# A change to a kernel

A Trainium2 kernel in raw Bass. Each change is traced through the code before it is run; then its result is given, and at the end why.

## The inputs

From the reference program:

~~~python
kernel_name = 'mk_decoder_postln_d1_seqx_r4_f8de18'
~~~

The reference program's inputs, by name, type and shape:

~~~text
x: float32 [8, 256, 256]
ctx_1024: float32 [8, 256, 256]
L0_attn_qkv_w: float32 [256, 768]
L0_attn_c1: float32 []
L0_attn_c2: float32 []
L0_attn_conv1_w: float32 [4, 1, 3]
L0_attn_gn_g: float32 [4]
L0_attn_gn_b: float32 [4]
L0_attn_conv2_w: float32 [1, 4, 3]
L0_attn_conv2_b: float32 [1]
L0_attn_ch_w1: float32 [256, 64]
L0_attn_ch_b1: float32 [64]
L0_attn_ch_w2: float32 [64, 256]
L0_attn_ch_b2: float32 [256]
L0_attn_proj_w: float32 [256, 256]
L0_attn_proj_b: float32 [256]
L0_xattn_Wq: float32 [256, 256]
L0_xattn_Wk: float32 [256, 256]
L0_xattn_Wv: float32 [256, 256]
L0_xattn_Wo: float32 [256, 256]
L0_xattn_W1: float32 [256, 256]
L0_xattn_b1: float32 [256]
L0_xattn_W2: float32 [256, 256]
L0_xattn_b2: float32 [256]
L0_xattn_ln1_g: float32 [256]
L0_xattn_ln1_b: float32 [256]
L0_xattn_ln2_g: float32 [256]
L0_xattn_ln2_b: float32 [256]
L0_ffn_in_proj_w: float32 [768, 256]
L0_ffn_in_proj_b: float32 [768]
L0_ffn_out_proj_w: float32 [256, 256]
L0_ffn_out_proj_b: float32 [256]
L0_ffn_ln1_g: float32 [256]
L0_ffn_ln1_b: float32 [256]
L0_ffn_ln2_g: float32 [256]
L0_ffn_ln2_b: float32 [256]
L0_ffn_w_group: float32 [256, 4]
L0_ffn_b_group: float32 [4]
L0_ffn_w_expert: float32 [4, 256, 2]
L0_ffn_b_expert: float32 [4, 2]
L0_ffn_w1: float32 [8, 256, 512]
L0_ffn_b1: float32 [8, 512]
L0_ffn_w2: float32 [8, 512, 256]
L0_ffn_b2: float32 [8, 256]
~~~

## The kernel

This version passes the check below. Parts that the changes do not touch are left out, as marked.

~~~python
from contextlib import ExitStack
import concourse.bass as bass
from concourse import mybir
F32 = mybir.dt.float32
F32R = mybir.dt.float32r
I32 = mybir.dt.int32
BF16 = mybir.dt.bfloat16
ALU = mybir.AluOpType
ACT = mybir.ActivationFunctionType
AX = mybir.AxisListType
P = 128
B, S, D = 8, 256, 256
T = S // P
C = D // P
NT = B * T
H, HD = 16, 16
HC = H // C
HBIAS = 11
G, EPG = 4, 2
E = G * EPG
F = 512
FC = F // P
CH4 = 4
R = D // 4
EPS = 1e-5
PAIRS = B // 2
TILES = NT + E - 1
ROW = 2 * D
QUADS = H // 4
UNITS = (H // 2) * T
W_PROJ, W_K, W_K2, W_V, W_Q, W_Q2, W_O, W_1, W_2, W_KB, W_KB2, W_QB, W_QB2, W_VB, W_OB = range(15)
WEIGHTS = W_OB + 1
DW_LOADS = WEIGHTS + 2 * (2 * C - 1)
ORDER = (W_K, W_K2, W_V, W_PROJ, W_Q, W_Q2, W_O, W_1, W_2, W_KB, W_KB2, W_QB, W_QB2, W_VB, W_OB)
MM = ALU.mult
AD = ALU.add
SU = ALU.subtract
def build(nc, I, out):
    dram = {}
    def scratch(name, shape, dt=F32):
        t = nc.dram_tensor(name, shape, dt, kind="Internal").ap()
        dram[name] = t
        return t
# ... lines 44 to 46 left out
    with outer:
        def sbo(name, shape, dt=F32):
            return outer.enter_context(nc.sbuf_tensor(name, shape, dt))
# ... lines 50 to 56 left out
        bank = [outer.enter_context(nc.psum_tensor(f"bank{i}", [P, 512], F32)) for i in range(4)]
        pW = [outer.enter_context(nc.psum_tensor(f"wide{i}", [P, 1024], F32)) for i in range(2)]
        for wide in pW:
            bank += [wide[:, 0:512], wide[:, 512:1024]]
        pT, pD, pS = bank[0:2], bank[2:4], bank[4:8]
# ... lines 62 to 64 left out
        def sbd(name, shape, dt=F32):
            return dense.enter_context(nc.sbuf_tensor(name, shape, dt))
        dw = sbd("dw", [P, WEIGHTS, C, D])
        ahead = {"cin": [sbd(f"cin{l}", [P, T, D]) for l in range(2)], "x": [sbd(f"x{l}", [P, T, D]) for l in range(2)],
                 "pos": sbd("pos", [P, T, D]), "rows": sbd("rows", [P, 11, D]), "brow": sbd("brow", [P, 12]),
                 "hb": sbd("hb", [P, HBIAS]),
                 "wr": sbd("wr", [P, C, 12])}
        own = []
        def sem(name):
            own.append(nc.alloc_semaphore(name=name))
            return own[-1]
        def next_stage():
            nc.clear_and_free_semaphores(list(own))
            own.clear()
            nc.all_engine_barrier()
        gate_stage(nc, I, sem, ident, nhalf, stat, xsum, chan, wtok, dw, ahead, pT, pD, pS, vT_d)
        next_stage()
        attention_stage(nc, I, sem, ident, nhalf, chan, wtok, logit, dw, w1, b2, ahead, pT, pD, pW,
                        vT_d, xc_d)
        next_stage()
# ... lines 85 to 87 left out
def halves(t):
    return t[:, :, :].rearrange("p a b -> p (a b)")
def plain(pe, out, left, right, start=True, stop=True):
    n = len(left)
    last = None
    for c in range(n):
        last = pe.matmul(out, left[c], right[c], start=(start and c == 0), stop=(stop and c == n - 1))
    return last
def product(pe, out, left, right, start=True, stop=True):
    n = len(left)
    last = None
    for c in range(n):
        (lh, ll), (rh, rl) = left[c], right[c]
        pe.matmul(out, lh, rh, start=(start and c == 0), stop=False)
        pe.matmul(out, lh, rl, start=False, stop=False)
        last = pe.matmul(out, ll, rh, start=False, stop=(stop and c == n - 1))
    return last
class Chain:
    def __init__(self, eng, semaphore, per=0, i=0, base=0):
        self.eng, self.sem, self.per, self.i, self.base, self.n = eng, semaphore, per, i, base, 0
    def __call__(self, ins):
        self.n += 1
        ins.then_inc(self.sem, 1)
        self.eng.wait_ge(self.sem, self.i * self.per + self.base + self.n)
def gate_stage(nc, I, sem, ident, nhalf, stat, xsum, chan, wtok, dw, ahead, pT, pD, pS, vT_d):
    with ExitStack() as ctx:
        def sb(name, shape, dt=F32):
            return ctx.enter_context(nc.sbuf_tensor("g_" + name, shape, dt))
# ... lines 116 to 145 left out
        def sems(names):
            return (sem("g_" + n) for n in names.split())
# ... lines 148 to 159 left out
        STAT_STEPS = 8
# ... lines 161 to 194 left out
        SMALL = 16 * 10
        @block.gpsimd
        def _(pool):
# ... lines 198 to 202 left out
            pool.wait_ge(mask0, 5)
            pool.affine_select(out=ident[:, :], in_=ident[:, :], compare_op=ALU.not_equal, fill=1.0, base=0,
                               pattern=[[-1, P]], channel_multiplier=1).then_inc(masks, 1)
            pm = pairm[:, :].rearrange("p (g c) -> p g c", c=2)
            pool.affine_select(out=pm, in_=pm, compare_op=ALU.is_ge, fill=0.0, base=0,
                               pattern=[[-2, 16], [0, 2]], channel_multiplier=1).then_inc(masks, 1)
            for m in (selb, selq):
                pool.affine_select(out=m[:, :], in_=m[:, :], compare_op=ALU.is_ge, fill=0.0, base=0,
                                   pattern=[[-CH4, B]], channel_multiplier=1).then_inc(masks, 1)
            pool.wait_ge(masks, 4)
            pool.affine_select(out=pm, in_=pm, compare_op=ALU.is_ge, fill=0.0, base=1,
                               pattern=[[2, 16], [0, 2]], channel_multiplier=-1).then_inc(masks, 1)
            for m in (selb, selq):
                pool.affine_select(out=m[:, :], in_=m[:, :], compare_op=ALU.is_ge, fill=0.0, base=CH4 - 1,
                                   pattern=[[CH4, B]], channel_multiplier=-1).then_inc(masks, 1)
            pool.wait_ge(var_ok, 1)
# ... lines 219 to 227 left out
            def turn(i, l):
                pe.wait_ge(x_in[l], 16 * (i + 1))
                pe.wait_ge(x_lo[l], i + 1)
                for c in range(C):
                    for t in range(T):
                        last = pe.transpose(pX[l][:, c * S + t * P:c * S + (t + 1) * P],
                                            x[l][:, t, c * P:(c + 1) * P], ident[:, :])
                last.then_inc(x_tr[l], 1)
# ... lines 236 to 294 left out
            def split_hi(i, l):
                act.wait_ge(x_tr[l], i + 2)
                act.wait_ge(v_mm[l], i + 1)
                act.activation(halves(xh[l]), pX[l][:, :], ACT.Copy).then_inc(x_hi[l], 1)
            def keep_v(i, l):
                act.wait_ge(v_mm[l], i + 2)
                act.wait_ge(v_out[l], 16 * i + 1)
                act.activation(halves(vT[l]), pS[l][:, :], ACT.Copy).then_inc(v_sb[l], 1)
                act.wait_ge(v_sb[l], i + 2)
                act.dma_start(vT_d[bass.ds(2 * i + l, 1), :, :].rearrange("b p n -> p (b n)"),
                              halves(vT[l])).then_inc(v_out[l], 16)
# ... lines 306 to 322 left out
        def _(dve):
# ... lines 324 to 329 left out
            def split_lo(i, l):
                dve.wait_ge(x_hi[l], i + 1)
                dve.wait_ge(v_mm[l], i + 1)
                dve.tensor_reduce(xsum[:, :, bass.ds(2 * i + l, 1)].rearrange("p c o -> p (c o)"),
                                  pX[l][:, :].rearrange("p (c s) -> p c s", c=C), AX.X, AD).then_inc(x_sum, 1)
                dve.tensor_tensor(halves(xl[l]), pX[l][:, :], halves(xh[l]).bitcast(F32), SU).then_inc(x_lo[l], 1)
# ... lines 336 to 386 left out
            for ch in range(CH4):
                last = dve.tensor_copy(arep[:, :, :, ch:ch + 1].rearrange("p t b o -> p t (b o)"),
                                       t16[3][:, :].rearrange("p (b t) -> p t b", t=T))
                last.then_inc(arep_ok, 1) if ch == CH4 - 1 else None
            step(dve.memset(apad[:, :], 0.0))
            step(dve.memset(hpad[:, :], 0.0))
# ... lines 393 to 424 left out
            last.then_inc(ch_in, 1)
            dve.wait_ge(ch_ex, 1)
            step(dve.tensor_scalar(halves(ze[2]), halves(ze[1]), 1.0, None, AD))
            step(dve.reciprocal(halves(chan), halves(ze[2])))
            dve.wait_ge(y_mm, 1)
            dve.tensor_scalar(a8[0][:, :], pT[1][0:B, 0:S], gw["cb"][:, 0:1], None, AD).then_inc(sg_in, 1)
            dve.wait_ge(sg_ex, 1)
            step(dve.tensor_scalar(a8[2][:, :], a8[1][:, :], 1.0, None, AD))
            step(dve.reciprocal(a8[3][:, :], a8[2][:, :]))
            dve.tensor_reduce(c8[0][:, :], a8[3][:, :], AX.X, ALU.max, negate=True).then_inc(sm_in, 1)
            dve.wait_ge(sm_ex, 1)
            step(dve.reciprocal(c8[2][:, :], c8[1][:, :]))
            dve.tensor_scalar(a8[6][:, :], a8[4][:, :], c8[2][:, 0:1], None, MM).then_inc(wt_ok, 1)
            dve.wait_ge(wt_tr, 1)
            step(dve.tensor_copy(wtok[:, :, :].rearrange("p t b -> p (t b)"), pS[1][:, 0:T * B]))
R_PROJ, R_B2, R_BV, R_BO, R_XG1, R_XB1, R_XG2, R_XB2, R_FG1, R_FB1, R_FB2, R_FG2 = range(12)
QK_ROWS = HD
QKM_ROWS = QK_ROWS + 1
SLOTS, GROUP = 4, 32
HALVES = 2
HB = HC // HALVES
FIRST, MIDDLE, LAST, TAIL = 16, 27, 10, 4
ROUNDS = (H // 4) * T
SWAP = ROUNDS
END = 2 * ROUNDS
AT_PE = {
    "own": {0: 5.25, 1: 9.75, 2: 12.85, 3: 14.1, 4: 16, 5: 5.5},
    "tail": {0: 1, 2: 2},
    "middle": {0: 4, 2: 4.25, 3: 4.5, 6: 6, 8: 6.5, 9: 6.75, 11: 8, 12: 8.25, 16: 15.6, 18: 16.2, 19: 16.3, 21: 16.4, 22: 16.5},
    "last": {0: 4, 2: 4.25, 3: 4.5, 6: 8, 8: 12.7},
    "first": {0: 5.3, 2: 5.6, 3: 6.5, 4: 6.8, 5: 7.5, 6: 8.5, 7: 9.8, 10: 15.6, 12: 16.5, 13: 16.6},
}
AT_ACT = {
    "own": {0: 5.25, 1: 9},
    "tail": {},
    "middle": {1: 4, 7: 6, 10: 6.5, 17: 15.6, 20: 16.2, 21: 16.3, 23: 16.4, 24: 16.5},
    "last": {1: 4, 7: 8},
    "first": {1: 5.3, 3: 5.6, 4: 6.5, 5: 7.5, 11: 15.6, 14: 16.5, 15: 16.6},
}
AT_DVE = {
    "own": {2: 10, 3: 13, 4: 16.95, 5: 8.7},
    "tail": {1: 1, 3: 2},
    "middle": {4: 4, 5: 5.5, 13: 8.5, 14: 9, 15: 11},
    "last": {4: 4, 5: 5.5, 9: 12.7},
    "first": {8: 8.5, 9: 11},
}
AT_POOL = {
    "own": {},
    "tail": {},
    "middle": {4: 0, 5: 2.5, 13: 4.25, 14: 16.7, 15: 16.95},
    "last": {4: 8.7},
    "first": {0: 4.75, 8: 8.7, 9: 16.95},
}
AT_SP = {
    "own": {0: 1.5, 1: 11},
    "tail": {},
    "middle": {4: 0, 26: 16.45},
    "last": {5: 8.95},
    "first": {},
}
FILL_TAIL, FILL_AO = 2, 2
FILL_SECOND = ({1: 1, 2: 1, 3: 3}, {3: 3})
class Events:
    def __init__(self, semaphore, n, unit=1):
        self.s, self.n, self.unit = semaphore, n, unit
    def at(self, i, k):
        return (i * self.n + (k + 1)) * self.unit + 1
def opened(eng, *lanes):
    for lane in lanes:
        for e in lane:
            eng.sem_inc(e.s, 1)
def attention_stage(nc, I, sem, ident, nhalf, chan, wtok, logit, dw, w1, b2, ahead, pT, pD, pW,
                    vT_d, xc_d):
    with ExitStack() as ctx:
        def sb(name, shape, dt=F32):
            return ctx.enter_context(nc.sbuf_tensor("a_" + name, shape, dt))
        def both(name, shape, dt=F32):
            return [sb(f"{name}{l}", shape, dt) for l in range(2)]
        cin, x, pos, rows, brow, hb, wr = (ahead[n] for n in "cin x pos rows brow hb wr".split())
        Q, K = both("Q", [P, SLOTS, S]), both("K", [P, SLOTS, S])
        Ex = both("E", [P, T, 4, S])
        va = both("va", [P, T, H, 2 * HD])
        cu = sb("cu", [P, QUADS, S])
        nmax = both("nmax", [P, T, H])
        mrow = sb("mrow", [HC, HALVES, S])
        rsum = both("rsum", [P, T, H])
        x1, x2, x4, q, ao = (both(n, [P, T, D]) for n in "x1 x2 x4 q ao".split())
# ... lines 512 to 515 left out
        def one(name):
            return sem("a_" + name)
        def lane(name, n, unit=1):
            return [Events(sem(f"a_{name}{l}"), n, unit) for l in range(2)]
        def lanes(names, n):
            return [lane(name, n) for name in names.split()]
# ... lines 522 to 539 left out
        block = ctx.enter_context(nc.Block())
        def walk(eng, at, attention, own, tail, first, middle, last):
            def beside(*parts):
                steps = sorted((at[kind][n], k, n) for k, (kind, _, _) in enumerate(parts) for n in at[kind])
                def call(p):
                    for where, k, n in steps:
                        if int(where) == p:
                            parts[k][1](*parts[k][2], n)
                return call
            def behind(i, l, a):
                return (("own", own, (i, l, a)),
                        ("tail", tail, (i, 0, a) if l == 1 else (i, 1, 0) if a == 1 else (i - 1, 1, 1)))
            def pair(i, more):
                attention(i, 1, 0, beside(*behind(i, 1, 0), ("middle", middle, (i, 0))))
                attention(i, 0, 1, beside(*behind(i, 0, 1), ("middle", middle, (i, 1))))
                if more:
                    attention(i, 1, 1, beside(*behind(i, 1, 1), ("last", last, (i, 0)), ("first", first, (i + 1, 0))))
                    attention(i + 1, 0, 0, beside(*behind(i + 1, 0, 0), ("last", last, (i, 1)), ("first", first, (i + 1, 1))))
                else:
                    attention(i, 1, 1, beside(*behind(i, 1, 1), ("last", last, (i, 0))))
            for n in range(FIRST):
                if n in at["first"]:
                    first(0, 0, n)
            attention(0, 0, 0, beside(("own", own, (0, 0, 0)), ("first", first, (0, 1))))
            for i in range(PAIRS):
                pair(i, i < PAIRS - 1)
            for n in range(TAIL):
                if n in at["tail"]:
                    tail(PAIRS - 1, 1, 1, n)
            for n in range(LAST):
                if n in at["last"]:
                    last(PAIRS - 1, 1, n)
        def tok(t):
            return slice(t * P, (t + 1) * P)
        def number(l, a):
            return (a * 2 + l) * ROUNDS
        def goes_on(i):
            return i < PAIRS - 1
        def group(g, n):
            return slice(GROUP * g, GROUP * g + n)
        @block.sync
        def _(sp):
            opened(sp, cin_in, x_in, vT_in, x4_w, x5_w, *max_r)
            def load_cin(i, l):
                sp.dma_start(cin[l][:, :, :], I["ctx"][2 * i + l:2 * i + l + 1, :, :].rearrange(
                    "b (t p) d -> p (b t) d", p=P)).then_inc(cin_in[l].s, 16)
            def load_x(i, l):
                sp.dma_start(x[l][:, :, :], I["x"][2 * i + l:2 * i + l + 1, :, :].rearrange(
                    "b (t p) d -> p (b t) d", p=P)).then_inc(x_in[l].s, 16)
            def load_v(i, l):
                sp.dma_start(halves(vT[l]), vT_d[2 * i + l:2 * i + l + 1, :, :].rearrange("b p n -> p (b n)")
                             ).then_inc(vT_in[l].s, 16)
            def own(i, l, a, h):
                sp.wait_ge(mx_hi[l].s, mx_hi[l].at(i, 2 * a + h))
                sp.dma_start(Q[l][QK_ROWS:P:GROUP, h * 2:h * 2 + 2, :], mrow[:, h, :]).then_inc(max_r[h][l].s, 16)
            def attention(i, l, a, beside):
                for p in range(END + 1):
                    beside(p)
            def tail(i, l, a, n):
                pass
            def first(i, l, n):
                pass
            def middle(i, l, n):
                if n == 4 and goes_on(i):
                    sp.wait_ge(tr_cin[l].s, tr_cin[l].at(i, 0))
                    load_cin(i + 1, l)
                    sp.wait_ge(p_rd[l].s, p_rd[l].at(i, 0))
                    load_x(i + 1, l)
                    sp.wait_ge(hi_v[l].s, hi_v[l].at(i, 0))
                    load_v(i + 1, l)
                elif n == 26:
                    sp.wait_ge(x4f_ok[l].s, x4f_ok[l].at(i, 0))
                    sp.dma_start(xc_d[(2 * i + l) * S:(2 * i + l + 1) * S, D:ROW].rearrange("(t p) d -> p t d", p=P),
                                 x1[l][:, :, :]).then_inc(x4_w[l].s, 16)
            def last(i, l, n):
                if n == 5:
                    sp.wait_ge(ln1[l].s, ln1[l].at(i, 1))
                    sp.dma_start(xc_d[(2 * i + l) * S:(2 * i + l + 1) * S, 0:D].rearrange("(t p) d -> p t d", p=P),
                                 x2[l][:, :, :]).then_inc(x5_w[l].s, 16)
# ... lines 619 to 623 left out
            sp.dma_start(b2[:, :, :], I["b2"].partition_broadcast(P)).then_inc(w1_in, 16)
            walk(sp, AT_SP, attention, own, tail, first, middle, last)
            sp.wait_ge(w1_in, 32)
            for l in range(2):
# ... lines 628 to 630 left out
        def _(pool):
            opened(pool, cin_ok, xb_ok, rs_ok, q_ok, x1b_ok, x2b_ok, x4b_ok, x4f_ok)
            ones = Chain(pool, ones_ok)
            def set_ones(l):
                ones(pool.memset(va[l][:, :, :, :], 1.0))
            def row(r):
                return rows[:, r, :].unsqueeze(1).to_broadcast([P, T, D])
            def full(t):
                return t[:, :, :]
            def power(i, l, k):
                pool.wait_ge(var_ok[l].s, var_ok[l].at(i, k))
                pool.tensor_tensor(rstd[l][:, :], var[l][:, :], nhalf[:, 0:T], ALU.pow).then_inc(rs_ok[l].s, 1)
            def attention(i, l, a, beside):
                for p in range(END + 1):
                    beside(p)
            def own(i, l, a, n):
                pass
            def tail(i, l, a, n):
                pass
            def first(i, l, n):
                if n == 0:
                    pool.wait_ge(cin_in[l].s, cin_in[l].at(i, 0))
# ... lines 653 to 660 left out
                elif n == 9:
# ... lines 662 to 665 left out
                    pool.tensor_tensor(full(x4[l]), full(x1[l]), row(R_XB2), AD).then_inc(x1b_ok[l].s, 1)
            def middle(i, l, n):
                if n == 4:
                    power(i, l, 1)
                elif n == 5:
                    pool.wait_ge(ln1[l].s, ln1[l].at(i, 0))
                    pool.tensor_tensor(full(q[l]), full(x2[l]), row(R_B2), AD).then_inc(x2b_ok[l].s, 1)
                elif n == 13:
                    power(i, l, 2)
                elif n == 14:
                    power(i, l, 3)
                elif n == 15:
                    pool.wait_ge(ln3[l].s, ln3[l].at(i, 0))
                    pool.tensor_tensor(full(q[l]), full(x4[l]), row(R_BO), AD).then_inc(x4b_ok[l].s, 1)
                    pool.tensor_tensor(full(x1[l]), full(x4[l]), row(R_FB2), AD).then_inc(x4f_ok[l].s, 1)
            def last(i, l, n):
                if n == 4:
                    power(i, l, 4)
            walk(pool, AT_POOL, attention, own, tail, first, middle, last)
        @block.tensor
        def _(pe):
            opened(pe, tr_cin, tr_q, tr_x4, mm_p, mm_w1, mm_w2, mm_r, tr_ao, tr_x2, mm_o, mm_k, mm_v, mm_q, cx_tr, mx_tr)
            for e in (s1, s2, av):
                pe.sem_inc(e.s, 1)
            def turn(bank, src, done):
                for c in range(C):
                    for t in range(T):
                        last = pe.transpose(bank[:, c * S + t * P:c * S + (t + 1) * P],
                                            src[:, t, c * P:(c + 1) * P], ident[:, :])
                last.then_inc(done.s, 1)
            def warm(bank, n):
                for _ in range(n):
                    pe.matmul(bank[:, 0:S], ident[:, :], dw[:, W_K, 0, :], start=True, stop=True)
            def fill(bank, n):
                for _ in range(n):
                    pe.matmul(bank[:, 0:P], ident[:, :], dw[:, W_K, 0, 0:P], start=True, stop=True)
            def residual(l, bank):
                pe.matmul(bank[:, :], ident[:, :], halves(q[l]), start=True, stop=False)
            def by_token(l, src, w, bank, t, start=True):
                return plain(pe, bank[:, t * D:(t + 1) * D], [src[l][:, c, tok(t)] for c in range(C)],
                             [dw[:, w, c, :] for c in range(C)], start, start or t == T - 1)
            def by_feature(l, w, bank, m):
                return plain(pe, bank[:, m * S:(m + 1) * S], [dw[:, w, c, tok(m)] for c in range(C)],
                             [th[l][:, c, :] for c in range(C)])
            def heads(l, w, bank, done):
                for m in range(2):
                    last = by_feature(l, w, bank, m)
                last.then_inc(done[l].s, 1)
            def spare(l, a):
                return (pT, pD)[a][l]
            def values(i, l, a, g):
                pe.wait_ge(ex.s, ex.at(i, number(l, a) + 2 * g + 1))
                bank = (pT, pD)[g % 2][l]
                if g >= 2:
                    pe.wait_ge(cu_ok[l].s, cu_ok[l].at(i, a * QUADS + g - 2))
                elif g == 0:
                    pe.wait_ge(mx_hi[l].s, mx_hi[l].at(i, 2 * a + HALVES - 1))
                    if a == 0:
                        pe.wait_ge(v_sb[l].s, v_sb[l].at(i, 0))
                    else:
                        pe.wait_ge(va_b[l].s, va_b[l].at(i, 0))
                elif a == 0:
                    pe.wait_ge(qh_ok[l].s, qh_ok[l].at(i, 1))
                else:
                    pe.wait_ge(va_b[l].s, va_b[l].at(i, 0))
                for kt in range(T):
                    for h in range(4):
                        last = pe.matmul(bank[32 * h:32 * h + 32, 0:S], va[l][:, kt, HC * (h // 2) + 2 * g + h % 2, :],
                                         Ex[g % 2][:, kt, h, :], start=(kt == 0), stop=(kt == T - 1))
                last.then_inc(av.s, 1)
            def scores(r, left, right, rows, l, done):
                jj, t = divmod(r, T)
                for e in range(2):
                    for c in range(C):
                        part_ = group(2 * (jj % 2) + c, rows)
                        s = 2 * (jj // 2) + e
                        last = pe.matmul(pW[r % 2][:, c * 512 + e * S:c * 512 + (e + 1) * S], left[l][part_, s, tok(t)],
                                         right[l][part_, s, :], start=True, stop=True)
                last.then_inc(done.s, 1)
            def attention(i, l, a, beside):
                beside(0)
                for r in range(ROUNDS):
# ... lines 748 to 752 left out
                    if r < 2:
                        pe.wait_ge(ex.s, ex.at(i, max(n - 2, -1)))
                    else:
                        pe.wait_ge(mx.s, mx.at(i, n - 2))
                    scores(r, Q, K, QK_ROWS, l, s1)
                    beside(1 + r)
                for r in range(ROUNDS):
# ... lines 760 to 763 left out
                    if r < 2:
                        pe.wait_ge(mx.s, mx.at(i, n + ROUNDS - 2))
                    else:
                        pe.wait_ge(ex.s, ex.at(i, n - 2))
                    scores(r, K, Q, QKM_ROWS, l, s2)
                    if l == a and r in FILL_SECOND[a]:
                        if a == 1:
                            pe.wait_ge(va_b[l].s, va_b[l].at(i, 0))
                        fill(pD[l], FILL_SECOND[a][r])
                    beside(1 + SWAP + r)
            def own(i, l, a, n):
                if n < HALVES:
                    turn_maxima(i, l, a, n)
                elif n == 5:
                    if a == 1:
                        by_token(l, th, W_VB, pD[l], 0)
                        by_token(l, th, W_VB, pD[l], 1).then_inc(mm_v[l].s, 1)
                else:
                    values(i, l, a, n - HALVES)
            def turn_maxima(i, l, a, h):
                pe.wait_ge(mx.s, mx.at(i, number(l, a) + (h + 1) * (ROUNDS // HALVES) - 1))
                if h > 0:
                    pe.wait_ge(mx_hi[l].s, mx_hi[l].at(i, 2 * a + h - 1))
                else:
                    pe.wait_ge(qh_ok[l].s, qh_ok[l].at(i, 2 * a + 1))
                for t in range(T):
                    last = pe.transpose(pT[l][0:HC, h * S + t * P:h * S + (t + 1) * P],
                                        nmax[l][:, t, h * HC:(h + 1) * HC], ident[:, :])
                last.then_inc(mx_tr[l].s, 1)
            def tail(i, l, a, n):
                if n == 0:
                    values(i, l, a, QUADS - 1)
                elif n == 2:
                    if goes_on(i) or a == 0 or l == 0:
                        fill(spare(1 - l, a if l == 0 else 1 - a), FILL_TAIL)
                    pe.wait_ge(cu_ok[l].s, cu_ok[l].at(i, (a + 1) * QUADS - 1))
                    for t in range(T):
                        bank = (pT, pD)[t][l]
                        for g in range(QUADS):
                            last = pe.transpose(bank[:, g * P:(g + 1) * P], cu[:, g, tok(t)], ident[:, :])
                    last.then_inc(cx_tr[l].s, 1)
            def first(i, l, n):
                if n == 0:
                    pe.wait_ge(cin_ok[l].s, cin_ok[l].at(i, 0))
                    pe.wait_ge(hi_ao[l].s, hi_ao[l].at(i, -1))
                    turn(pT[l], cin[l], tr_cin[l])
                elif n == 2:
                    pe.wait_ge(hi_cin[l].s, hi_cin[l].at(i, 0))
                    heads(l, W_K, pT[l], mm_k)
                elif n == 3:
                    pe.wait_ge(cen_o[l].s, cen_o[l].at(i, -1))
                    heads(l, W_K2, pD[l], mm_k)
                elif n == 4:
                    pe.wait_ge(kh_ok[l].s, kh_ok[l].at(i, 0))
                    by_token(l, th, W_V, pT[l], 0)
                elif n == 5:
                    by_token(l, th, W_V, pT[l], 1).then_inc(mm_v[l].s, 1)
                elif n == 6:
                    pe.wait_ge(hi_v[l].s, hi_v[l].at(i, 0))
                    pe.wait_ge(kh_ok[l].s, kh_ok[l].at(i, 1))
                    by_token(l, thv, W_PROJ, pD[l], 0)
                elif n == 7:
                    by_token(l, thv, W_PROJ, pD[l], 1).then_inc(mm_p[l].s, 1)
                elif n == 10:
                    pe.wait_ge(q_ok[l].s, q_ok[l].at(i, 0))
                    pe.wait_ge(p_rd[l].s, p_rd[l].at(i, 0))
                    turn(pD[l], q[l], tr_q[l])
                elif n == 12:
                    pe.wait_ge(hi_q[l].s, hi_q[l].at(i, 0))
                    pe.wait_ge(v_sb[l].s, v_sb[l].at(i, 0))
                    pe.wait_ge(lg_ok[l].s, lg_ok[l].at(i, -1))
                    heads(l, W_Q, pT[l], mm_q)
                elif n == 13:
                    heads(l, W_Q2, pD[l], mm_q)
            def middle(i, l, n):
                if n == 0:
                    fill(spare(1 - l, l), FILL_AO)
                    pe.wait_ge(cx_ok[l].s, cx_ok[l].at(i, 0))
                    turn(pT[l], ao[l], tr_ao[l])
                elif n == 2:
                    residual(l, pD[l])
                    pe.wait_ge(hi_ao[l].s, hi_ao[l].at(i, 0))
                    by_token(l, th, W_O, pD[l], 0, False)
                elif n == 3:
                    by_token(l, th, W_O, pD[l], 1, False).then_inc(mm_o[l].s, 1)
                elif n == 6:
                    warm(pT[l], (4, 2)[l])
                    pe.wait_ge(ln1[l].s, ln1[l].at(i, 0))
                    turn(pT[l], x2[l], tr_x2[l])
                elif n == 8:
                    pe.wait_ge(cen_o[l].s, cen_o[l].at(i, 0))
                    pe.wait_ge(hi_x2[l].s, hi_x2[l].at(i, 0))
                    by_feature(l, W_1, pD[l], 0)
                elif n == 9:
                    by_feature(l, W_1, pD[l], 1).then_inc(mm_w1[l].s, 1)
                elif n == 11:
                    pe.wait_ge(x2b_ok[l].s, x2b_ok[l].at(i, 0))
                    residual(l, pT[l])
                    pe.wait_ge(hi_r[l].s, hi_r[l].at(i, 0))
                    by_token(l, th, W_2, pT[l], 0, False)
                elif n == 12:
                    by_token(l, th, W_2, pT[l], 1, False).then_inc(mm_w2[l].s, 1)
                elif n == 16:
                    pe.wait_ge(ln3[l].s, ln3[l].at(i, 0))
                    turn(pT[l], x4[l], tr_x4[l])
                elif n == 18:
                    pe.wait_ge(hi_x4[l].s, hi_x4[l].at(i, 0))
                    heads(l, W_KB, pD[l], mm_k)
                elif n == 19:
                    heads(l, W_KB2, pT[l], mm_k)
                elif n == 21:
                    pe.wait_ge(kh_ok[l].s, kh_ok[l].at(i, 2))
                    heads(l, W_QB, pD[l], mm_q)
                elif n == 22:
                    pe.wait_ge(kh_ok[l].s, kh_ok[l].at(i, 3))
                    heads(l, W_QB2, pT[l], mm_q)
            def last(i, l, n):
                if n == 0:
                    if goes_on(i) or l == 0:
                        fill(spare(1 - l, 1 - l), FILL_AO)
                    pe.wait_ge(cx_ok[l].s, cx_ok[l].at(i, 1))
                    turn(pT[l], ao[l], tr_ao[l])
                elif n == 2:
                    pe.wait_ge(x4b_ok[l].s, x4b_ok[l].at(i, 0))
                    residual(l, pD[l])
                    pe.wait_ge(hi_ao[l].s, hi_ao[l].at(i, 1))
                    by_token(l, th, W_OB, pD[l], 0, False)
                elif n == 3:
                    by_token(l, th, W_OB, pD[l], 1, False).then_inc(mm_o[l].s, 1)
                elif n == 6:
                    pe.wait_ge(ln1[l].s, ln1[l].at(i, 1))
                    if goes_on(i):
                        pe.wait_ge(v_sb[l].s, v_sb[l].at(i + 1, 0))
                    turn(pT[l], x2[l], tr_x2[l])
                elif n == 8:
                    pe.wait_ge(hi_x5[l].s, hi_x5[l].at(i, 0))
                    for t in range(T):
                        last_ = plain(pe, pT[l][:, t * 12:(t + 1) * 12], [tx[l][:, c, tok(t)] for c in range(C)],
                                      [wr[:, c, :] for c in range(C)])
                    last_.then_inc(mm_r[l].s, 1)
            walk(pe, AT_PE, attention, own, tail, first, middle, last)
        @block.scalar
        def _(act):
            opened(act, hi_cin, hi_v, v_sb, hi_q, hi_x2, hi_r, hi_x4, hi_x5, hi_ao, kh_ok, qh_ok, mx_hi)
            act.sem_inc(ex.s, 1)
            def turned(l, dst, done):
                act.activation(halves(dst[l]), pT[l][:, :], ACT.Copy).then_inc(done[l].s, 1)
            def half_of(tile, l, h):
                return tile[l][:, 2 * h:2 * h + 2, :].rearrange("p a b -> p (a b)")
            def heads_biased(tile, l, h, bank, col, done):
                for m in range(2):
                    last = act.activation(tile[l][:, 2 * h + m, :], bank[:, m * S:(m + 1) * S], ACT.Identity,
                                          bias=hb[:, col + 2 * h + m:col + 2 * h + m + 1])
                last.then_inc(done[l].s, 1)
            def attention(i, l, a, beside):
                for p in range(1 + SWAP):
                    beside(p)
                for r in range(ROUNDS):
                    g, kt = divmod(r, T)
                    n = number(l, a) + r
                    if kt == 0:
                        act.wait_ge(av.s, av.at(i, max((a * 2 + l) * QUADS + g - 2, -1)))
                    act.wait_ge(s2.s, s2.at(i, n))
                    act.activation(Ex[g % 2][:, kt, :, :], pW[r % 2][:, :].rearrange("p (h s) -> p h s", h=4),
                                   ACT.Exp, scale=HD ** -0.5).then_inc(ex.s, 1)
                    beside(1 + SWAP + r)
            def own(i, l, a, h):
                act.wait_ge(mx_tr[l].s, mx_tr[l].at(i, 2 * a + h))
                if l == 1:
                    act.wait_ge(max_r[h][0].s, max_r[h][0].at(i, a))
                else:
                    act.wait_ge(max_r[h][1].s, max_r[h][1].at(i, a - 1))
                act.activation(mrow[:, h, :], pT[l][0:HC, h * S:(h + 1) * S], ACT.Copy).then_inc(mx_hi[l].s, 1)
            def tail(i, l, a, n):
                pass
            def first(i, l, n):
                if n == 1:
                    act.wait_ge(tr_cin[l].s, tr_cin[l].at(i, 0))
# ... lines 942 to 964 left out
                elif n == 14 or n == 15:
                    h, bank = n - 14, (pT, pD)[n - 14][l]
                    act.wait_ge(mm_q[l].s, mm_q[l].at(i, h))
                    act.activation(half_of(Q, l, h), bank[:, :], ACT.Copy).then_inc(qh_ok[l].s, 1)
            def middle(i, l, n):
                if n == 1:
                    act.wait_ge(tr_ao[l].s, tr_ao[l].at(i, 0))
                    act.wait_ge(mm_q[l].s, mm_q[l].at(i, 0))
                    turned(l, th, hi_ao)
                elif n == 7:
                    act.wait_ge(tr_x2[l].s, tr_x2[l].at(i, 0))
                    act.wait_ge(mm_o[l].s, mm_o[l].at(i, 0))
                    turned(l, th, hi_x2)
                elif n == 10:
                    act.wait_ge(mm_w1[l].s, mm_w1[l].at(i, 0))
                    for m in range(C):
                        last_ = act.activation(th[l][:, m, :], pD[l][:, m * S:(m + 1) * S], ACT.Relu,
                                               bias=hb[:, 9 + m:10 + m])
                    last_.then_inc(hi_r[l].s, 1)
                elif n == 17:
                    act.wait_ge(tr_x4[l].s, tr_x4[l].at(i, 0))
                    act.wait_ge(mm_w2[l].s, mm_w2[l].at(i, 0))
                    turned(l, th, hi_x4)
                elif n == 20 or n == 21:
                    act.wait_ge(mm_k[l].s, mm_k[l].at(i, 2 + n - 20))
                    heads_biased(K, l, n - 20, (pD, pT)[n - 20][l], 1, kh_ok)
                elif n == 23 or n == 24:
                    act.wait_ge(mm_q[l].s, mm_q[l].at(i, 2 + n - 23))
                    heads_biased(Q, l, n - 23, (pD, pT)[n - 23][l], 5, qh_ok)
            def last(i, l, n):
                if n == 1:
                    act.wait_ge(tr_ao[l].s, tr_ao[l].at(i, 1))
                    act.wait_ge(mm_v[l].s, mm_v[l].at(i, 1))
                    turned(l, th, hi_ao)
                elif n == 7:
                    act.wait_ge(tr_x2[l].s, tr_x2[l].at(i, 1))
                    act.wait_ge(mm_r[l].s, mm_r[l].at(i, -1))
                    turned(l, tx, hi_x5)
            walk(act, AT_ACT, attention, own, tail, first, middle, last)
        @block.vector
        def _(dve):
# ... lines 1006 to 1008 left out
            def moments(i, l, y):
                for t in range(T):
                    last = dve.bn_stats(bn[l][:, t, :], y(t))
                chain(last)
                dve.memset(tick[:, :], 0.0)
                for t in range(T):
                    last = dve.bn_aggr(mv[l][:, t, :], bn[l][:, t, :])
                chain(last)
                dve.tensor_scalar(var[l][:, :], mv[l][:, :, 1:2].rearrange("p t o -> p (t o)"), EPS, None, AD
                                  ).then_inc(var_ok[l].s, 1)
            def tile_of(y, l):
                return lambda t: y[l][:, t, :]
            def normed(i, l, bank, gain, done, k):
                moments(i, l, lambda t: bank[l][:, t * D:(t + 1) * D])
                for t in range(T):
                    last = dve.scalar_tensor_tensor(x2[l][:, t, :], bank[l][:, t * D:(t + 1) * D], mv[l][:, t, 0:1],
                                                    rows[:, gain, :], SU, MM)
                last.then_inc(done[l].s, 1)
                dve.wait_ge(done[l].s, done[l].at(i, k))
            def scaled(i, l, k, y, done, bias=None, out=None):
                dve.wait_ge(rs_ok[l].s, rs_ok[l].at(i, k))
                for t in range(T):
# ... lines 1031 to 1033 left out
                    elif bias is not None:
                        last = dve.scalar_tensor_tensor(y[l][:, t, :], y[l][:, t, :], rstd[l][:, t:t + 1],
                                                        rows[:, bias, :], MM, AD)
                    else:
                        last = dve.tensor_scalar(y[l][:, t, :], y[l][:, t, :], mv[l][:, t, 0:1],
                                                 rstd[l][:, t:t + 1], SU, MM)
                last.then_inc(done[l].s, 1)
            def attention(i, l, a, beside):
                beside(0)
                for r in range(ROUNDS):
                    jj, t = divmod(r, T)
                    dve.wait_ge(s1.s, s1.at(i, number(l, a) + r))
                    dve.tensor_reduce(nmax[l][:, t, :].rearrange("p (h q c e) -> p h q c e", h=HALVES, c=C, q=2)[
                                          :, jj // 2, jj % 2, :, :],
                                      pW[r % 2][:, :].rearrange("p (c e s) -> p c e s", c=C, e=2),
                                      AX.X, ALU.max, negate=True).then_inc(mx.s, 1)
                    beside(1 + r)
                for p in range(1 + SWAP, END + 1):
                    beside(p)
            def own(i, l, a, n):
                if n == 5:
                    if a == 1:
                        dve.wait_ge(mm_v[l].s, mm_v[l].at(i, 1))
                        dve.tensor_tensor(va[l][:, :, :, 0:HD],
                                          pD[l][:, :].rearrange("p (t h d) -> p t h d", t=T, h=H),
                                          rows[:, R_BV, :].rearrange("p (h d) -> p h d", h=H).unsqueeze(1
                                              ).to_broadcast([P, T, H, HD]), AD).then_inc(va_b[l].s, 1)
                else:
                    context(i, l, a, n - HALVES)
            def context(i, l, a, g):
                dve.wait_ge(av.s, av.at(i, (a * 2 + l) * QUADS + g))
                dve.tensor_copy(cu[:, g, :], (pT, pD)[g % 2][l][:, 0:S]).then_inc(cu_ok[l].s, 1)
            def tail(i, l, a, n):
                if n == 1:
                    context(i, l, a, QUADS - 1)
                elif n == 3:
# ... lines 1070 to 1079 left out
                    last.then_inc(cx_ok[l].s, 1)
            def first(i, l, n):
                if n == 8:
                    dve.wait_ge(mm_p[l].s, mm_p[l].at(i, 0))
# ... lines 1084 to 1091 left out
                elif n == 9:
                    scaled(i, l, 0, x1, ln_x1)
            def middle(i, l, n):
                if n == 4:
                    dve.wait_ge(x5_w[l].s, x5_w[l].at(i, -1))
                    dve.wait_ge(mm_o[l].s, mm_o[l].at(i, 0))
                    normed(i, l, pD, R_XG1, cen_o, 0)
                elif n == 5:
                    scaled(i, l, 1, x2, ln1, bias=R_XB1)
                elif n == 13:
                    dve.wait_ge(mm_w2[l].s, mm_w2[l].at(i, 0))
                    normed(i, l, pT, R_XG2, cen_w, 0)
                elif n == 14:
                    dve.wait_ge(x1b_ok[l].s, x1b_ok[l].at(i, 0))
                    scaled(i, l, 2, x2, ln2, out=x4)
                    dve.wait_ge(ln2[l].s, ln2[l].at(i, 0))
                    moments(i, l, tile_of(x4, l))
                elif n == 15:
                    scaled(i, l, 3, x4, ln3)
            def last(i, l, n):
                if n == 4:
                    dve.wait_ge(mm_o[l].s, mm_o[l].at(i, 1))
                    normed(i, l, pD, R_FG1, cen_o, 1)
                elif n == 5:
                    scaled(i, l, 4, x2, ln1, bias=R_FB1)
                elif n == 9:
                    dve.wait_ge(mm_r[l].s, mm_r[l].at(i, 0))
                    dve.tensor_tensor(logit[:, (2 * i + l) * T:(2 * i + l + 1) * T, :],
                                      pT[l][:, 0:T * 12].rearrange("p (t n) -> p t n", t=T),
                                      brow[:, :].unsqueeze(1).to_broadcast([P, T, 12]), AD).then_inc(lg_ok[l].s, 1)
            walk(dve, AT_DVE, attention, own, tail, first, middle, last)
XB, UB = 11, 4
AHEAD = 8
def moe_stage(nc, I, sem, ident, nhalf, logit, w1, b2, bank, xc_d, out):
    with ExitStack() as ctx:
        def sb(name, shape, dt=F32):
            return ctx.enter_context(nc.sbuf_tensor("m_" + name, shape, dt))
        def some(n, name, shape, dt=F32):
            return [sb(f"{name}{l}", shape, dt) for l in range(n)]
# ... lines 1131 to 1170 left out
        def one(name):
            return sem("m_" + name)
# ... lines 1173 to 1191 left out
        def there(c):
            return 0 <= c < TILES
        def done(eng, semaphore, c):
            if c >= 0:
                eng.wait_ge(semaphore, c + 1)
        def expert(eng, c):
            return eng.value_load(texp_i[0:1, c:c + 1], min_val=0, max_val=E - 1)
        def flat(t):
            return t[:, :, :].rearrange("p a b -> p (a b)")
        block = ctx.enter_context(nc.Block())
        @block.sync
        def _(sp):
            sp.dma_start(cst[:, :], I["cst"].partition_broadcast(P)).then_inc(cst_in, 16)
            sp.dma_start(b1r[:, :], I["b1"].rearrange("e (m p) -> (e m) p", p=P)).then_inc(b_in, 16)
            for e in range(E):
                sp.dma_start(w2[:, e, :, :], I["w2"][e].rearrange("(c p) f -> p c f", p=P)).then_inc(w_in, 16)
            for l in range(2):
                sp.wait_ge(out_w[l], 16 * ((TILES + 1 - l) // 2))
        @block.gpsimd
        def _(pool):
# ... lines 1212 to 1220 left out
            pool.wait_ge(m0, 6)
            pool.affine_select(out=nup[:, :], in_=nup[:, :], compare_op=ALU.is_ge, fill=0.0, base=0,
                               pattern=[[-1, P]], channel_multiplier=1).then_inc(masks, 1)
            pool.memset(keep[:, :, 0:1], 0.0).then_inc(keep_ok, 1)
            def gather(c):
                done(pool, u_ok, c - XB)
                pool.indirect_dma_start(out=xs[c % XB][:, :], out_offset=None, in_=xc_d,
                                        in_offset=bass.IndirectOffsetOnAxis(ap=ids[:, c:c + 1], axis=0)
                                        ).then_inc(xs_in[c % XB], 16)
            def powers(c):
                a, b = (0 if there(c) else 1), (2 if there(c - 1) else 1)
                if there(c):
                    done(pool, var1_ok, c)
                if there(c - 1):
                    done(pool, var2_ok, c - 1)
                done(pool, o_ok, c - 1 - UB)
                pool.tensor_tensor(rstd[c % UB][:, a:b], var[c % UB][:, a:b], nhalf[:, a:b], ALU.pow).then_inc(rs_ok, 1)
# ... lines 1238 to 1256 left out
            def warm(n):
                for _ in range(n):
                    pe.matmul(pY[1][:, 0:D], ident[:, :], b2[:, 0, :], start=True, stop=True)
# ... lines 1260 to 1475 left out
            def first_a(c):
                e = expert(dve, c)
                done(dve, y_mm, c)
                done(dve, z_ok, c - 2)
                dve.tensor_tensor(y[c % 2][:, :], pY[c % 2][:, 0:D], b2[:, bass.ds(e, 1), :].rearrange("p o f -> p (o f)"), AD
                                  ).then_inc(y_ok, 1)
            def first_b(c):
                done(dve, y_ok, c)
                done(dve, c_ok, c - 2)
                dve.scalar_tensor_tensor(z[c % 2][:, :], y[c % 2][:, :], gates[:, c:c + 1], xs[c % XB][:, 0:D],
                                         MM, AD).then_inc(z_ok, 1)
            def first_c(c):
                done(dve, z_ok, c)
                dve.bn_stats(bn1[c % 2][:, :], z[c % 2][:, :]).then_inc(s1_ok, 1)
            def first_d(c):
                done(dve, s1_ok, c)
                dve.bn_aggr(mv1[c % 2][:, :], bn1[c % 2][:, :]).then_inc(a1_ok, 1)
            def first_e(c):
                done(dve, a1_ok, c)
                dve.tensor_scalar(var[c % UB][:, 0:1], mv1[c % 2][:, 1:2], EPS, None, AD).then_inc(var1_ok, 1)
                dve.scalar_tensor_tensor(z[c % 2][:, :], z[c % 2][:, :], mv1[c % 2][:, 0:1], gain[:, :], SU, MM
                                         ).then_inc(c_ok, 1)
            def second_a(c):
                done(dve, rs_ok, c)
                done(dve, c_ok, c)
                done(dve, o_ok, c - UB)
                dve.scalar_tensor_tensor(u[c % UB][:, :], z[c % 2][:, :], rstd[c % UB][:, 0:1], xs[c % XB][:, D:ROW],
                                         MM, AD).then_inc(u_ok, 1)
            def second_b(c):
                done(dve, u_ok, c)
                dve.bn_stats(bn2[c % 2][:, :], u[c % UB][:, :]).then_inc(s2_ok, 1)
            def second_c(c):
                done(dve, s2_ok, c)
                dve.bn_aggr(mv2[c % UB][:, :], bn2[c % 2][:, :]).then_inc(a2_ok, 1)
            def second_d(c):
                done(dve, a2_ok, c)
                dve.tensor_scalar(var[(c + 1) % UB][:, 1:2], mv2[c % UB][:, 1:2], EPS, None, AD).then_inc(var2_ok, 1)
            def shift(c):
                done(dve, rs_ok, c + 1)
                dve.scalar_tensor_tensor(mr[c % UB][:, :], mv2[c % UB][:, 0:1], -1.0, rstd[(c + 1) % UB][:, 1:2], MM, MM
                                         ).then_inc(mr_ok, 1)
# ... lines 1517 to 1534 left out
def layouts(inputs):
# ... lines 1536 to 1540 left out
    a["g_c1w"] = np.tile(g["L0_attn_conv1_w"].reshape(CH4, 3), (B, 1))
    a["g_c2w"] = np.tile(g["L0_attn_conv2_w"].reshape(CH4, 3), (B, 1))
    a["g_gg"] = np.tile(g["L0_attn_gn_g"].reshape(CH4, 1), (B, 1))
    a["g_gb"] = np.tile(g["L0_attn_gn_b"].reshape(CH4, 1), (B, 1))
    a["g_cb"] = np.tile(g["L0_attn_conv2_b"].reshape(1, 1), (B, 1))
    a["g_w1"], a["g_b1"] = g["L0_attn_ch_w1"], g["L0_attn_ch_b1"].reshape(R, 1)
    a["g_w2"], a["g_b2"] = g["L0_attn_ch_w2"], g["L0_attn_ch_b2"].reshape(C, P).T
    def by_slot(w):
        s = w.shape[:-1]
        out = np.zeros(s + (2, 2, 2, C, GROUP), np.float32)
        out[..., :HD] = np.moveaxis(w.reshape(s + (C, 2, 2, 2, HD)), -5, -2)\
            .swapaxes(-4, -3)
        return out.reshape(s + (SLOTS * P,))
# ... lines 1554 to 1577 left out
def kernel(**inputs):
    import concourse.bacc as _bacc
    from concourse.bass_utils import run_bass_kernel_spmd as _run
    nc = _bacc.Bacc("TRN2", target_bir_lowering=False, num_devices=1)
    arrays, I = {}, {}
    for name, a in layouts(inputs).items():
        arrays[f"in_{name}_dram"] = a
        I[name] = nc.dram_tensor(f"in_{name}_dram", a.shape, mybir.dt.from_np(a.dtype), kind="ExternalInput").ap()
    out = nc.dram_tensor("out_dram", (B, S, D), F32, kind="ExternalOutput").ap()
    build(nc, I, out)
    r = _run(nc, [arrays], core_ids=[0])
    return r.results[0]["out_dram"]
~~~

## The check

Each version is built for the chip and then run in the instruction-level simulator with its race detector on. The run must end, and the outputs must be finite and agree with the reference within bounds. A version can fail by a data race, a semaphore race, a deadlock, NaN or inf, wrong values, a read of memory that it has not written, or a refusal by the build. The simulator fills memory that was never written with NaN and refuses most reads of bytes that still belong to an earlier tile.

## Change 1, to the kernel above

~~~diff
--- before.py
+++ after.py
@@ -448,25 +448,25 @@
 SWAP = ROUNDS
 END = 2 * ROUNDS
 AT_PE = {
-    "own": {0: 5.25, 1: 9.75, 2: 12.85, 3: 14.1, 4: 16, 5: 5.5},
-    "tail": {0: 1, 2: 2},
-    "middle": {0: 4, 2: 4.25, 3: 4.5, 6: 6, 8: 6.5, 9: 6.75, 11: 8, 12: 8.25, 16: 15.6, 18: 16.2, 19: 16.3, 21: 16.4, 22: 16.5},
-    "last": {0: 4, 2: 4.25, 3: 4.5, 6: 8, 8: 12.7},
-    "first": {0: 5.3, 2: 5.6, 3: 6.5, 4: 6.8, 5: 7.5, 6: 8.5, 7: 9.8, 10: 15.6, 12: 16.5, 13: 16.6},
+    "own": {0: 5.25, 1: 9.75, 2: 12.85, 3: 14.1, 4: 16.2, 5: 2.5},
+    "tail": {0: 0, 2: 0},
+    "middle": {0: 0, 2: 0.5, 3: 0.75, 6: 1.5, 8: 4.75, 9: 6.25, 11: 8.75, 12: 9.75, 16: 16.7, 18: 16.75, 19: 16.8, 21: 16.85, 22: 16.9},
+    "last": {0: 0, 2: 0.25, 3: 2.25, 6: 7.25, 8: 14.7},
+    "first": {0: 2.5, 2: 3, 3: 4.25, 4: 5.75, 5: 6, 6: 8.25, 7: 10.75, 10: 15.45, 12: 16.95, 13: 16.95},
 }
 AT_ACT = {
-    "own": {0: 5.25, 1: 9},
+    "own": {0: 5.75, 1: 8.5},
     "tail": {},
-    "middle": {1: 4, 7: 6, 10: 6.5, 17: 15.6, 20: 16.2, 21: 16.3, 23: 16.4, 24: 16.5},
-    "last": {1: 4, 7: 8},
-    "first": {1: 5.3, 3: 5.6, 4: 6.5, 5: 7.5, 11: 15.6, 14: 16.5, 15: 16.6},
+    "middle": {1: 0, 7: 2, 10: 7.25, 17: 14.95, 20: 16.45, 21: 16.5, 23: 16.6, 24: 16.95},
+    "last": {1: 0, 7: 7.5},
+    "first": {1: 1, 3: 4, 4: 4.75, 5: 6.25, 11: 15.45, 14: 16.95, 15: 16.96},
 }
 AT_DVE = {
-    "own": {2: 10, 3: 13, 4: 16.95, 5: 8.7},
-    "tail": {1: 1, 3: 2},
-    "middle": {4: 4, 5: 5.5, 13: 8.5, 14: 9, 15: 11},
-    "last": {4: 4, 5: 5.5, 9: 12.7},
-    "first": {8: 8.5, 9: 11},
+    "own": {2: 15.45, 3: 15.7, 4: 16.95, 5: 5.5},
+    "tail": {1: 0, 3: 0},
+    "middle": {4: 0, 5: 0.25, 13: 12.2, 14: 14.45, 15: 16.2},
+    "last": {4: 1.75, 5: 4.75, 9: 16.7},
+    "first": {8: 11.5, 9: 12.25},
 }
 AT_POOL = {
     "own": {},
~~~

### Trace

1. Hunk lines, in order.
 - `AT_PE` own: values g=2 moves to 16.2, W_VB projection to 2.5 (pT, pD, av, mm_v).
 - `AT_PE` tail: steps 0 and 2 move from 1 and 2 to 0 (values g=3, fill of a spare bank, cu transposes, cx_tr).
 - `AT_PE` middle, last, first: most steps move; middle 0, 2, 3 and last 0, 2 fall at p=0 (tr_ao, mm_o); first 12 and 13 go to 16.95 (mm_q).
 - `AT_ACT`: own maxima copies at 5.75 and 8.5; middle 1 at 0, 17 at 14.95, 24 at 16.95; last 1 at 0; first 14, 15 at 16.95 and 16.96 (th, Q, K, qh_ok).
 - `AT_DVE`: own contexts at 15.45, 15.7, 16.95; tail at 0; the norms move.
 No shape, buffer or semaphore is added, so space and operand legality are unchanged.

2. Order rule. `steps = sorted((at[kind][n], k, n) ...)` and `if int(where) == p` give the program order. PE runs `beside(0)` before the round loop, `beside(1 + r)` after first-half scores r, and `beside(1 + SWAP + r)` after second-half scores r, with ROUNDS=8 and END=16. ACT runs p=0 to 8 without exps, then one exp before each of p=9 to 16. DVE does one reduce before each of p=1 to 8.

3. Does ACT at 8.5 deadlock with PE at 9.75? ACT own 1 waits mx_tr before exp 0. PE reaches p=9 after second-half scores 0, which waits `mx.at(i, n + ROUNDS - 2)`, a DVE reduce. `turn_maxima` h=1 waits mx 7 and mx_hi 0, the latter from ACT own 0 at 5.75. In middle, PE 11 at 8.75 needs hi_r, from ACT 10 at 7.25, before that wait. No cycle appears here.

4. Does ACT 17 at 14.95 stall the exps? It sits after exp 5 and waits tr_x4 from PE 16 at 16.7. PE needs second scores 6 and 7, which wait ex 4 and ex 5, both issued. PE own 4 (values g=2) waits `number + 5`, met, and cu_ok g=0 from DVE 15.45. PE 16 needs ln3 from DVE 15 at 16.2, which needs rs_ok from pool 14, fed by DVE 14 at 14.45. PE then turns x4, ACT 17 runs, and PE 18 at 16.75 gets hi_x4. The chain ends.

5. Does p=0 close? In phase attention(0,1,0), PE tail 0 waits ex 7 of attention(0,0,0) and cu_ok[0] g=1 (DVE 15.7). DVE tail 1 and 3 follow, giving cx_ok; PE middle 0 gives tr_ao; ACT middle 1 gives hi_ao; PE middle 2 and 3 give mm_o; DVE middle 4 and 5 follow with pool middle 4 at 0. No step needs a score of the new phase.

6. Last and first in phase attention(i,1,1). DVE last 4 at 1.75 waits mm_o from PE last 3 at 2.25. PE must issue scores 0 and 1 first, and these wait only on ex (`if r < 2`), so it gets to p=2. PE first 3 at 4.25 then has cen_o. PE last 6 at 7.25 needs v_sb(i+1), whose PE source is first 5 at 6; the ACT body of first 5 at 6.25 is left out. PE first 12 at 16.95 needs lg_ok from DVE last 9 at 16.7, fed by PE 14.7. No cycle is seen in the printed lines.

7. Now the banks touched at p=0. In the first phase, attention(0,0,0) with first(0,1), PE ends p=16 with own 4 (16.2), then first 12: `heads(l, W_Q, pT[l], mm_q)` into pT[1], and first 13 into pD[1]. ACT 14 at 16.95 waits mm_q[1] and runs `act.activation(half_of(Q, l, h), bank[:, :], ACT.Copy).then_inc(qh_ok[l].s, 1)` reading pT[1], all 512 columns.

8. The next PE work is `beside(0)` of attention(0,1,0). Tail is (0,0,0). Tail 0 is `values(0,0,0,3)` into pD[0]. Tail 2 comes next: `fill(spare(1 - l, a if l == 0 else 1 - a), FILL_TAIL)` with l=0, a=0 gives spare(1,0) = pT[1]. Its two matmuls write pT[1] columns 0 to 127 with start=True.

9. Is that fill behind the ACT read of pT[1]? PE waits between heads W_Q and the fill:
 - first 13: none.
 - tail 0: `pe.wait_ge(ex.s, ex.at(i, number(l, a) + 2 * g + 1))`, exp 7 of attention(0,0,0). ACT issues exp 7 before its p=16 steps, hence before step 14.
 - tail 0: cu_ok[0] for g=1, from DVE own 3 at 15.7, which depends on av g=1 only.
 - The fill stands ahead of the `cu_ok` wait inside tail 2.
 Neither wait reaches qh_ok[1]. The left-out lines 748 to 752 stand in the round loop, after `beside(0)`, so they cannot close it. At the old tail place of 2, the fill followed rounds 0 and 1 and whatever those lines wait for.

10. Could timing or another edge order it? ACT 14 starts only when mm_q[1] for W_Q is raised, and PE has only four W_Q2 matmuls and eight value matmuls before the fill. No semaphore chain from qh_ok[1] returns to PE there. TensorE writes and a ScalarE read thus meet unordered in one bank and the same quadrants. The Trainium skill's PSUM page says any two engines on one bank and quadrant at once collide and that the hardware does not arbitrate. If the fill wins, Q of pair member 1 also takes identity-times-weight values.

11. Repeats. In attention(0,0,1), tail is (i,1,0) and spare(0,1) = pD[0]. ACT middle 23 reads pD[0] at the preceding p=16 after PE 21 at 16.85. PE 22 waits kh_ok only, and the fill again precedes the qh_ok use. In attention(0,1,1), spare(1,1) = pD[1] has the same shape. Middle 0 also issues `fill(spare(1 - l, l), FILL_AO)` at p=0 on pT[1] in the first phase, later than the first offence; by then the cu_ok wait for context 3 has passed, but that is DVE progress and says nothing of ACT's Q copy.

12. Weighing: the round schedules of ACT, PE and DVE seem to progress, so no deadlock is found before the second attention. The missing order between the fill of pT[1] and the Q copy from pT[1] exists on every schedule and is met at the start of attention(0,1,0), before any output is compared. The forecast is a data race on a PSUM bank.

Verdict before the run: it fails with a data race (chance of passing: 4 in 100).

### Result

The version failed with a data race.

~~~text
PsumBankConflict: PSUM bank conflict (core 0): PE WRITE(bank1) and the earlier Activation READ(bank1) both use PSUM bank 1, partitions 0-31, and nothing orders them: the earlier instruction is Activation instruction #55 and engine PE is only synchronized with Activation instructions through #54.
Prior Instruction I-4607 : ACT Activation wait:S[a_mm_q1]>=2 out=[dt.float32@a_Q1_set:[[1024, 128], [1, 512]]] in=[dt.float32@bank1_set:[[512, 128], [1, 512]], 0, 1, 0] func=ActivationFunctionType.Copy  update:S[a_qh_ok1]++1
Current Instruction I-1329 :  PE Matmult out=[dt.float32@bank1_set:[[512, 128], [1, 128]]] in=[dt.float32@dw_set+512:[[7680, 128], [1, 128]], dt.float32@ident_set:[[128, 128], [1, 128]]] start_tensor_calc=True stop_tensor_calc=True tile_size=(128, 128) tile_position=(0, 0) 
~~~

## Trying a fix

Step 9 found this fault. PE I-1329 is the 128-column `fill` of tail 2 into `bank1`, which is `pT[1]`. Activation #55, I-4607, is first 14's Q copy behind `a_mm_q1`. PE knows Activation only through #54. The fill needs `qh_ok` of the lane and half whose bank it takes. The same wait serves the later `FILL_AO` fills.

~~~diff
--- before.py
+++ after.py
@@ -796,5 +796,7 @@
                 elif n == 2:
                     if goes_on(i) or a == 0 or l == 0:
-                        fill(spare(1 - l, a if l == 0 else 1 - a), FILL_TAIL)
+                        m, b = 1 - l, (a if l == 0 else 1 - a)
+                        pe.wait_ge(qh_ok[m].s, qh_ok[m].at(i + l * a, 2 * b))
+                        fill(spare(m, b), FILL_TAIL)
                     pe.wait_ge(cu_ok[l].s, cu_ok[l].at(i, (a + 1) * QUADS - 1))
                     for t in range(T):
~~~

The waits name Q copies (i, 0) and (i, 2) of lane 1, (i, 2) of lane 0 and (i + 1, 0) of lane 0, each the last read of the bank to be filled. Every such copy stands in the preceding phase on ACT and needs only matmuls that PE has already issued, so no cycle appears. The fills of middle 0 and last 0 follow on the same banks. The risk is a second fault in the other moved steps, above all behind the left-out waits. Chance of passing: 79 in 100.

The patched version passed the check.

The run confirms that the one added wait, which names four Q copies according to lane and attention, meets the fault and that the moved steps end without deadlock; the patched version was not run on a chip. This cures the fault: in each case the wait names the last ACT read of the bank filled, and all moved places stay. It gives up the overlap of the tail 2 fill, and of the cu transposes behind it, with that Q copy. The fills of middle 0 and last 0 have no `qh_ok` wait of their own; they rely on tail 2 standing before them at place 0, which the sort by place and then by part gives.

## Why change 1 failed

The deciding rule, in the message and the Trainium skill's PSUM page, is that two engines on one bank and quadrant must be ordered. The page says the hardware does not arbitrate, so overlap on a chip gives an error and wrong reads (not run). Before the change, tail 2 stood at place 2, behind scores 0 and 1 of the new phase, likely with a `qh_ok` wait in left-out lines.

The trace in hindsight. The forecast was right. Steps 8 and 9 decided it, and both hold. Step 6 says more than the print: scores 0 and 1 "wait only on ex" holds for the printed lines alone, since lines 748 to 752 of the same round loop are left out. Recounted: four W_Q2 matmuls, eight value matmuls, and `at(0, 0)` = 2 all hold. The further fills of step 11, on `pD[0]`, `pD[1]` and `pT[1]`, follow from the same printed lines; the failing run stopped before showing them, and the patched version puts a `qh_ok` wait ahead of them all. Step 11 misplaces one fill: middle 0 first runs in `attention(0,1,0)`, the second phase by step 7's count, not in the first; its bank, `pT[1]`, is named rightly. Step 6 left progress partly open, on the unprinted ACT body of first 5. The patched version keeps the same tables and ends, so the simulator finds no deadlock in them.

To carry over. When steps of a software pipeline move ahead of a phase's first round, check each of their accesses to a PSUM bank, the writes of dummy matmuls included: find the last access of that bank and quadrant by another engine, read or write, and the wait, already passed on the issuing engine, that covers it.
